# A change to a kernel

A Trainium2 kernel in raw Bass. Each change is traced through the code before it is run; then its result is given, and at the end why.

## The inputs

From the reference program:

~~~python
kernel_name = 'mk_seq_postln_d1_jaxref_r8_450cb3'
_drawn_inputs = setup_inputs
def setup_inputs(seed: int=0):
    np.random.seed(seed)
    _w = jnp.asarray
    def _L0_attn_setup():
        import jax, jax.numpy as jnp
        import numpy as np
        import math
        EMBED_DIM = 128
        NUM_HEADS = 16
        HEAD_DIM = EMBED_DIM // NUM_HEADS
        key = jax.random.key(seed)
        ks = jax.random.split(key, 5)
        B, S, D = (2, 256, EMBED_DIM)
        s = 1.0 / math.sqrt(D)
        x = jax.random.normal(ks[0], (B, S, D), dtype=jnp.float32)
        W_qkv = jax.random.normal(ks[1], (3 * D, D), dtype=jnp.float32) * s
        b_qkv = jax.random.normal(ks[2], (3 * D,), dtype=jnp.float32) * 0.01
        W_out = jax.random.normal(ks[3], (D, D), dtype=jnp.float32) * s
        b_out = jax.random.normal(ks[4], (D,), dtype=jnp.float32) * 0.01
        return {'x': x, 'W_qkv': W_qkv, 'b_qkv': b_qkv, 'W_out': W_out, 'b_out': b_out}
    _L0_attn_in = _L0_attn_setup()
    def _L0_ffn_setup():
        import jax, jax.numpy as jnp
        import numpy as np
        TOP_K = 8
        key = jax.random.key(seed)
        ks = jax.random.split(key, 6)
        B, S, D, F, E = (2, 128, 128, 64, 64)
        x = jax.random.normal(ks[0], (B, S, D), dtype=jnp.float32)
        centroids = jax.random.normal(ks[1], (E, D), dtype=jnp.float32) * 0.05
        expert_biases = jnp.zeros((E,), dtype=jnp.float32)
        Ws_up = jax.random.normal(ks[2], (D, F), dtype=jnp.float32) / np.sqrt(D)
        Ws_down = jax.random.normal(ks[3], (F, D), dtype=jnp.float32) / np.sqrt(F)
        W_up = jax.random.normal(ks[4], (E, D, F), dtype=jnp.float32) / np.sqrt(D)
        W_down = jax.random.normal(ks[5], (E, F, D), dtype=jnp.float32) / np.sqrt(F)
        return {'x': x, 'centroids': centroids, 'expert_biases': expert_biases, 'Ws_up': Ws_up, 'Ws_down': Ws_down, 'W_up': W_up, 'W_down': W_down}
    _L0_ffn_in = _L0_ffn_setup()
    _d = {'L0_attn_x': _L0_attn_in['x'], 'L0_attn_W_qkv': _L0_attn_in['W_qkv'], 'L0_attn_b_qkv': _L0_attn_in['b_qkv'], 'L0_attn_W_out': _L0_attn_in['W_out'], 'L0_attn_b_out': _L0_attn_in['b_out'], 'L0_ffn_centroids': _L0_ffn_in['centroids'], 'L0_ffn_expert_biases': _L0_ffn_in['expert_biases'], 'L0_ffn_Ws_up': _L0_ffn_in['Ws_up'], 'L0_ffn_Ws_down': _L0_ffn_in['Ws_down'], 'L0_ffn_W_up': _L0_ffn_in['W_up'], 'L0_ffn_W_down': _L0_ffn_in['W_down']}
    _x0 = _d['L0_attn_x']
    _d['L0_attn_x'] = jax.random.normal(jax.random.fold_in(jax.random.key(seed), 1), (4, 1024, 128), dtype=_x0.dtype)
    del _x0
    return _d
def setup_inputs(seed=0):
    import zlib
    import numpy as np
    out = dict(_drawn_inputs(seed))
    spreads = {'L0_ffn_expert_biases': (0.0, 0.1)}
    factors = {}
    for name, (base, spread) in spreads.items():
        noise = np.random.default_rng([zlib.crc32(name.encode()), seed]).standard_normal(out[name].shape)
        drawn = base * np.exp(spread * noise) if base else spread * noise
        out[name] = jnp.asarray(drawn.astype(out[name].dtype))
    for name, factor in factors.items():
        out[name] = (out[name] * factor).astype(out[name].dtype)
    return out
~~~

## The kernel

This version passes the check below. Parts that the changes do not touch are left out, as marked.

~~~python
import numpy as np
import concourse.bass as bass
from concourse import mybir
from contextlib import ExitStack
B, S, D, H, HD = 4, 1024, 128, 16, 8
E, F, TOPK = 64, 64, 8
T = B * S
NT = T // 128
HG = 4
NG = B * H // HG
NQT = S // 128
NPART = 3
ROWS_QK = NPART * NPART * HD
ROWS_BIAS = 2 * NQT * NPART
ROW_MAX = ROWS_QK + ROWS_BIAS
BETA = 48.0
STEPS = 2 * NQT
LAG = 2
NP_SLOTS = 4
TILES = NQT * HG
PARTS_OUT = (16 * 2 * NPART, 16 * NPART)
LOADS = 5
EPS = 1e-5
TAKEN = -3.0e38
def host_constants():
    bf16 = mybir.dt.np(mybir.dt.bfloat16)
    def parts(v):
        out, rest = [], v.astype(np.float32)
        for _ in range(NPART):
            p = rest.astype(bf16)
            out.append(p)
            rest = rest - p.astype(np.float32)
        return out
# ... lines 34 to 66 left out
def build(nc, a, out):
    f32, bf16, f16, f32r = mybir.dt.float32, mybir.dt.bfloat16, mybir.dt.float16, mybir.dt.float32r
    ALU, ACT, AX = mybir.AluOpType, mybir.ActivationFunctionType, mybir.AxisListType
    ds = bass.ds
    ctx = ExitStack()
    with ctx:
        def sb(name, shape, dt=f32):
            return ctx.enter_context(nc.sbuf_tensor(name, shape, dt))
        def ps(name, shape, dt=f32):
            return ctx.enter_context(nc.psum_tensor(name, shape, dt))
        def sem(name):
            return ctx.enter_context(nc.semaphore(name))
        q_parts = nc.dram_tensor("q_parts", [NPART, NG, HD, HG * S], bf16)
        k_parts = nc.dram_tensor("k_parts", [NG, NPART, HD, HG * S], bf16)
# ... lines 81 to 86 left out
        a_t = sb("a_t", [128, 2, 512])
        stats = sb("stats", [128, NT, 6])
        mean_var = sb("mean_var", [128, NT, 2])
# ... lines 90 to 94 left out
        def sb1(name, shape, dt=f32):
            return early.enter_context(nc.sbuf_tensor(name, shape, dt))
# ... lines 97 to 156 left out
        ring_b = ps("ring_b", [128, 2, 512])
        ring_u = ps("ring_u", [128, 2, 512])
# ... lines 159 to 178 left out
        a_free = sem("a_free")
        dve_chain = sem("dve_chain")
        max_split = sem("max_split")
        max_in = sem("max_in")
        st_full = sem("st_full")
# ... lines 184 to 189 left out
        res_ready = sem("res_ready")
        at_full = sem("at_full")
        at_sb = sem("at_sb")
        pr_full = sem("pr_full")
        pr_taken = sem("pr_taken")
        var_ready = sem("var_ready")
        std_ready = sem("std_ready")
        rstd_done = sem("rstd_done")
# ... lines 198 to 202 left out
        cent_split = sem("cent_split")
# ... lines 204 to 234 left out
        LD_CONST = 11 * 16
        N_CHUNK = NT // 4
        U_HALF = (E // 2 + 1) * 4
        DOWN_LAG = 3
# ... lines 239 to 257 left out
        def ring_list(first, last):
            return [x for s in range(STEPS) for x in ring_step(s, first, last)]
        FULL = len(ring_list(False, False))
        START = TILES + 1
        MAX_AT = 20
        def ring_base(i, first):
            return START if first else START - 1 + i * FULL
        def base_slot(first):
            return (START if first else START - 1) % 2
        def entry_of(kind, first, last):
            return ring_list(first, last).index(kind)
        LAST_ENTRY = START - 1 + (NG - 1) * FULL + len(ring_list(False, True)) + 1
        def tile_of(k):
            u, r = divmod(k, TILES // 2)
            return 4 * u + r % 4, r // 4
        def q_at(u, h, pos):
            return (u * HG + h) * 512 + pos
        def diag_index(s):
            qh, kt = divmod(s, NQT)
            return None if kt // 4 != qh else (s if qh == 0 else s - 8)
# ... lines 278 to 293 left out
            def parts_to_dram(j, parts=range(NPART)):
                b, isk = divmod(j, 2)
                if isk:
                    for c in parts:
                        sp.dma_start(k_parts[4 * b:4 * b + 4, c, :, :].rearrange("g d (h s) -> g (d h) s", h=HG),
                                     part_sb[:, 1, c, :]).then_inc(parts_out[1], 16)
                else:
                    for c in parts:
                        for u in range(2):
                            sp.dma_start(q_parts[c, 4 * b:4 * b + 4, :, 2048 * u:2048 * u + 2048].rearrange(
                                "g d (h s) -> (g d) h s", h=HG), part_sb[:, 0, c, 512 * u:512 * u + 512]
                            ).then_inc(parts_out[0], 16)
            def load_bias(n):
                sp.dma_start(k_stack[ROWS_QK:128, ds(n % 3, 1), :].rearrange("p a s -> p (a s)"),
                             a["k_rows"][ds(n % 4, 1), :, :].rearrange("a p s -> p (a s)")).then_inc(stacked, 16)
# ... lines 309 to 315 left out
            def load_stack(n):
                buf = n % 3
                sp.dma_start(k_stack[0:ROWS_QK, ds(buf, 1), :].rearrange("p a s -> p (a s)"),
                             k_parts[ds(n, 1), :, :, :].rearrange("a c d s -> a (c d) s")
                             .to_broadcast([NPART, NPART * HD, HG * S])).then_inc(stacked, 16)
                for i in range(NPART):
                    r = NPART * HD * i
                    sp.dma_start(q_stack[r:r + NPART * HD, ds(buf, 1), :].rearrange("p a s -> p (a s)"),
                                 q_parts[i:i + 1, ds(n, 1), :, :].rearrange("c a d s -> (c a) d s")
                                 .to_broadcast([NPART, HD, HG * S])).then_inc(stacked, 16)
            def load_corr(n, h):
                sp.dma_start(corr_add[:, h, 7 * 128:8 * 128],
                             a["corr_add"][ds((n % 4) * HG + h, 1), :, :].rearrange("a p k -> p (a k)")
                             ).then_inc(corr_ld[h], 16)
            def max_rows_in(n, u):
                buf = n % 3
                sp.dma_start(q_stack[ROW_MAX:ROW_MAX + NPART, ds(buf, 1), 2048 * u:2048 * u + 2048]
                             .rearrange("p a s -> p (a s)"), max_rows[:, u, :]).then_inc(max_in, 16)
# ... lines 334 to 359 left out
            def iteration(i, first, last, load):
                base = ring_base(i, first)
                sp.wait_ge(a_free, base + entry_of(("max", 1), first, last) + 1)
                sp.wait_ge(max_in, (2 * i + 1) * 16)
                max_rows_in(i, 1)
                if not last:
                    load_corr(i + 1, HG - 1)
                if load:
                    if not first:
                        sp.wait_ge(st_full, i * STEPS * HG)
                    sp.wait_ge(stacked, (i + 2) * 16 * LOADS)
                    load_bias(i + 2)
                    load_stack(i + 2)
                if not last:
                    for h in range(HG - 1):
                        if load:
                            sp.wait_ge(a_free, base + entry_of(("tile", 19 + 4 * h), first, last) + 1)
                            load_corr(i + 2, h)
                        if h == 0:
                            sp.wait_ge(a_free, base + entry_of(("max", 0), first, last) + 1)
                            sp.wait_ge(max_in, (2 * i + 2) * 16)
                            max_rows_in(i + 1, 0)
# ... lines 382 to 388 left out
            def load_pair(half, pair, par, first):
                if not first:
                    sp.wait_ge(w_split, half * (E // 2) + pair - 1)
                    sp.wait_ge(cb_full, (half * (E // 2) + pair - 1) * 4)
                sp.dma_start(w_raw[:, par, :], a["w_pairs"][ds(pair, 1), :, :].rearrange("a p n -> p (a n)")
                             ).then_inc(w_ld[par], 16)
                sp.dma_start(w_sel[:, par, :], a["select"][ds(pair, 1), :, :].rearrange("a p n -> p (a n)")
                             ).then_inc(w_ld[par], 16)
# ... lines 397 to 409 left out
        def _(pe):
# ... lines 411 to 423 left out
            def project_v(j):
                if j >= 2:
                    pe.wait_ge(v_taken, j - 1)
                pe.wait_ge(ld_x[j // 2], 16)
                for t in range(4):
                    nc.tensor.matmul(ring_u[:, j % 2, D * t:D * t + D], x_t[:, (4 * j + t) * 128:(4 * j + t + 1) * 128],
                                     w_qkv[:, 2 * D:3 * D], start=True, stop=False)
                    last = nc.tensor.matmul(ring_u[:, j % 2, D * t:D * t + D], ones[:, :], b_v[:, :],
                                            start=False, stop=True)
                last.then_inc(v_full, 1)
# ... lines 434 to 440 left out
            def tile_half(n, k, slot, half):
                qt, h = tile_of(k)
                buf = n % 3
                return nc.tensor.matmul(
                    ring_a[:, slot, 512 * half:512 * half + 512],
                    q_stack[0:ROW_MAX, ds(buf, 1), q_at(qt // 4, h, 128 * (qt % 4)):q_at(qt // 4, h, 128 * (qt % 4)) + 128]
                    .rearrange("p a s -> p (a s)"),
                    k_stack[0:ROW_MAX, ds(buf, 1), h * S + 512 * half:h * S + 512 * half + 512].rearrange("p a s -> p (a s)"),
                    start=True, stop=True)
            def transpose_attn(c, psum):
                for t in range(4):
                    last = nc.tensor.transpose(psum[:, 128 * t:128 * t + 128], attn[:, c // 2, c % 2, t, :],
                                               ident32[:, :])
                return last
            def project_out(c, psum):
                for t in range(4):
                    last = nc.tensor.matmul(psum[:, 128 * t:128 * t + 128], a_t[:, c % 2, 128 * t:128 * t + 128],
                                            w_out[:, :], start=True, stop=True)
                return last
            def units(n_tile, i, entry, kind, x, slot, first):
                def free():
                    pe.wait_ge(a_free, entry - 1)
                if kind == "tile":
                    def one():
                        free()
                        tile_half(n_tile, x, slot, 0)
                    return [one, lambda: tile_half(n_tile, x, slot, 1).then_inc(a_full, 1)]
                if kind == "max":
                    def one():
                        free()
                        g = i if x == 1 else i + 1
                        pe.wait_ge(max_split, 2 * g + x + 1)
                        nc.tensor.transpose(ring_a[0:NPART * 16, slot, 0:64].bitcast(bf16),
                                            max_parts[:, x, :, :].rearrange("p c n -> p (c n)"),
                                            ident16[:, :]).then_inc(a_full, 1)
                    return [one]
                if kind == "at":
                    def one():
                        pe.wait_ge(a_free, entry)
                        transpose_attn(x, ring_a[:, slot, 0:512]).then_inc(a_full, 1)
                    return [one]
                if kind == "pr":
                    def one():
                        pe.wait_ge(a_free, ring_base(i, first) + entry_of(("at", x), first, True) + 1)
                        project_out(x, ring_a[:, slot, 0:512]).then_inc(a_full, 1)
                    return [one]
                def one():
                    free()
                    pe.wait_ge(u_taken, 2 * i + 1 - x)
                    for t in range(4):
                        last = nc.tensor.transpose(ring_a[:, slot, 128 * t:128 * t + 128],
                                                   u_sb[:, x, 128 * t:128 * t + 128], ident32[:, :])
                    last.then_inc(a_full, 1)
                return [one]
            def p_t_v(i, s, h):
                qh, kt = divmod(s, NQT)
                if h == 0:
                    if kt == 0:
                        if not isinstance(i, int) or 2 * i + qh >= 2:
                            pe.wait_ge(u_taken, 2 * i + qh - 1)
                    if s in (0, 4):
                        pe.wait_ge(v_staged, 2 * i + s // 4 + 1)
                    if diag_index(s) is not None:
                        pe.wait_ge(diag_done, 8 * i + diag_index(s) + 1)
                if diag_index(s) is None:
                    pe.wait_ge(exp_done, (STEPS * i + s) * HG + h + 1)
                last = nc.tensor.matmul(ring_u[32 * h:32 * h + 32, qh, :], v_stage[:, kt, h, :],
                                        probs[:, s % NP_SLOTS, h, :], start=kt == 0, stop=kt == NQT - 1)
                if h == HG - 1:
                    last.then_inc(pv_done, 1)
# ... lines 511 to 515 left out
            for k in range(TILES):
# ... lines 517 to 519 left out
                if k >= 2:
                    pe.wait_ge(a_free, entry - 1)
                tile_half(0, k, entry % 2, 0)
                tile_half(0, k, entry % 2, 1).then_inc(a_full, 1)
# ... lines 524 to 527 left out
            def iteration(i, first, last):
                base, entry = ring_base(i, first), 0
                if not last:
                    pe.wait_ge(stacked, (i + 2) * 16 * LOADS)
                buf = i % 3
                for s in range(STEPS):
                    qh, kt = divmod(s, NQT)
                    work = []
                    for kind, x in ring_step(s, first, last):
                        work += units(i + 1, i, base + entry, kind, x, (base_slot(first) + entry) % 2, first)
                        entry += 1
                    if kt == 0:
                        pe.wait_ge(max_in, (2 * i + qh + 1) * 16)
                    def scores(h):
                        n = s * HG + h
                        if not (first and n < 2):
                            pe.wait_ge(exp_done, i * STEPS * HG + n - 1)
                        nc.tensor.matmul(
                            ring_b[:, h % 2, :],
                            k_stack[:, ds(buf, 1), h * S + 128 * kt:h * S + 128 * kt + 128].rearrange("p a s -> p (a s)"),
                            q_stack[:, ds(buf, 1), q_at(qh, h, 0):q_at(qh, h, 0) + 512].rearrange("p a s -> p (a s)"),
                            start=True, stop=True).then_inc(st_full, 1)
                    scores(0)
                    scores(1)
                    for h in range(HG):
                        if s >= LAG:
                            p_t_v(i, s - LAG, h)
                        elif not first:
                            p_t_v(i - 1, s - LAG + STEPS, h)
                    scores(2)
                    scores(3)
                    for call in work:
                        call()
            iteration(0, True, False)
            for i in range(1, NG - 1):
                iteration(i, False, False)
            iteration(NG - 1, False, True)
            for s in range(STEPS - LAG, STEPS):
                for h in range(HG):
                    p_t_v(NG - 1, s, h)
            units(0, NG, LAST_ENTRY - 1, "u", 1, (LAST_ENTRY - 1) % 2, False)[0]()
            pe.wait_ge(a_free, LAST_ENTRY)
            transpose_attn(N_CHUNK - 1, ring_b[:, 0, :]).then_inc(at_full, 1)
            pe.wait_ge(at_sb, 1)
            project_out(N_CHUNK - 1, ring_u[:, 0, :]).then_inc(pr_full, 1)
            pe.wait_ge(pr_taken, 1)
            pe.wait_ge(cent_split, 2)
            for c in range(N_CHUNK + 4):
                if c < N_CHUNK:
                    pe.wait_ge(normed_a, c + 1)
                    pe.wait_ge(normed_d, c + 1)
                    if c >= 2:
                        pe.wait_ge(xt_lo, c - 1)
                    for t in range(4):
                        last = nc.tensor.transpose(ring_b[:, c % 2, 128 * t:128 * t + 128], x1[:, 4 * c + t, :],
                                                   ident32[:, :])
                    last.then_inc(xt_full, 1)
                n = c - 1
                if 0 <= n < N_CHUNK:
                    pe.wait_ge(xt_lo, n + 1)
                    if n >= 2:
                        pe.wait_ge(aff_sb, n - 1)
                    tok = slice(512 * n, 512 * n + 512)
                    for m, (w, x) in enumerate(((cent_hi, x_hi), (cent_lo, x_hi), (cent_hi, x_lo))):
                        last = nc.tensor.matmul(ring_a[:, n % 2, 512:1024], w[:, :], x[:, tok], start=m == 0, stop=m == 2)
                    last.then_inc(afft_full, 1)
                n = c - 2
                if 0 <= n < N_CHUNK:
                    pe.wait_ge(aff_sb, n + 1)
                    if n >= 2:
                        pe.wait_ge(aff_taken, n - 1)
                    for t in range(4):
                        last = nc.tensor.transpose(ring_u[:, n % 2, 128 * t:128 * t + 128],
                                                   aff_t[:, n % 2, 128 * t:128 * t + 128], ident32[:, :])
                    last.then_inc(aff_full, 1)
                n = c - 4
                if n >= 0:
                    pe.wait_ge(cw_split, n + 1)
                    if n >= 2:
# ... lines 607 to 610 left out
                    last.then_inc(cwt_full, 1)
            pe.wait_ge(cwt_sb, N_CHUNK)
            def up(half, pair, par, q, skip):
                p = E // 2 if pair is None else pair
# ... lines 615 to 630 left out
            def finish(half, q):
                pe.wait_ge(acc_sb, 4 * half + q + 1)
                for t in range(4):
                    last = nc.tensor.transpose(acc[:, q, 128 * t:128 * t + 128],
                                               y_t[:, q, 128 * t:128 * t + 128], ident32[:, :])
                last.then_inc(yt_full, 1)
# ... lines 637 to 649 left out
            def pairs(half, j, first):
                for u in range(8):
                    if half and first and u < 4:
                        finish(0, u)
                    up(half, 2 * j + u // 4, u // 4, u % 4, first and half == 0 and u < 2)
                    if u >= DOWN_LAG:
                        d = u - DOWN_LAG
                        down(half, 2 * j + d // 4, d // 4, d % 4, start=first and d < 4)
                    elif not first:
                        down(half, 2 * j - 1, 1, u - DOWN_LAG + 4)
# ... lines 660 to 674 left out
        def _(act):
            scale = 1.0 / float(np.sqrt(HD))
            act.wait_ge(ld_first, 32)
            nc.scalar.mul(b_qs[:, 0:1], b_q[:, 0:1], scale).then_inc(act_chain, 1)
            nc.scalar.copy(b_qs[:, 1:2], b_q[:, 1:2]).then_inc(act_chain, 1)
            act.wait_ge(act_chain, 2)
            def take_qk(j):
# ... lines 682 to 692 left out
                act.wait_ge(act_chain, 3 + j)
                nc.scalar.copy(part_sb[:, j % 2, 0, :], qk32[:, j % 2, :]).then_inc(qk_taken, 1)
            def middle_part(j):
                if j < 2:
                    act.wait_ge(rest_d, j + 1)
                else:
                    act.wait_ge(rest_p, j - 1)
                nc.scalar.copy(part_sb[:, j % 2, 1, :], rest[:, j % 2, :]).then_inc(mid, 1)
            def take_v(j):
                b, half = divmod(j, 2)
                act.wait_ge(v_full, j + 1)
                nc.scalar.copy(v_all[:, 4 * b:4 * b + 4, 4 * half:4 * half + 4, :].rearrange("p g t c -> p t g c"),
                               ring_u[:, j % 2, :].rearrange("p (t g c) -> p t g c", t=4, g=4)).then_inc(v_taken, 1)
            take_qk(0)
            take_qk(1)
# ... lines 708 to 711 left out
            for j in range(2, 2 * B):
                take_qk(j)
                take_v(j)
                middle_part(j)
            def take_u(i, qh, done=False):
                act.wait_ge(pv_done, STEPS * i + NQT * (qh + 1))
                if not isinstance(i, int) or i > 0:
                    act.wait_ge(a_full, START - 1 + FULL * (i - 1 + qh) + entry_of(("u", qh), False, done) + 1)
                nc.scalar.copy(u_sb[:, qh, :], ring_u[:, qh, :]).then_inc(u_taken, 1)
            def iteration(i, first, last):
                for s in range(STEPS):
                    for h in range(HG):
                        n = s * HG + h
                        act.wait_ge(st_full, i * STEPS * HG + n + 1)
                        if h == 0 and not (first and s < NP_SLOTS):
                            act.wait_ge(pv_done, STEPS * i + s - NP_SLOTS + 1)
                        nc.scalar.activation(probs[:, s % NP_SLOTS, h, :], ring_b[:, h % 2, :], ACT.Exp
                                             ).then_inc(exp_done, 1)
                    if s == 2 and not first:
                        take_u(i - 1, 1)
                    if s == 10:
                        take_u(i, 0)
            act.wait_ge(low_p, 2 * B - 2)
            iteration(0, True, False)
            for i in range(1, NG - 1):
                iteration(i, False, False)
            iteration(NG - 1, False, True)
            take_u(NG - 1, 1, True)
            act.wait_ge(a_free, LAST_ENTRY)
            def std_dev(n, tiles):
                act.wait_ge(var_ready, n + 1)
                nc.scalar.activation(std[:, tiles], var_eps[:, tiles], ACT.Sqrt).then_inc(std_ready, 1)
            act.wait_ge(at_full, 1)
            nc.scalar.copy(a_t[:, (N_CHUNK - 1) % 2, :], ring_b[:, 0, :]).then_inc(at_sb, 1)
            std_dev(0, slice(0, NT))
            def norm(c):
                for t in range(4 * c, 4 * c + 2):
                    last = nc.scalar.activation(x1[:, t, :], x1[:, t, :], ACT.Identity,
                                                bias=shift[:, t:t + 1], scale=rstd[:, t:t + 1])
                last.then_inc(normed_a, 1)
            act.wait_ge(rstd_done, 1)
            norm(0)
            for c in range(N_CHUNK + 4):
                if c + 1 < N_CHUNK:
                    norm(c + 1)
                if c < N_CHUNK:
                    act.wait_ge(xt_full, c + 1)
                    nc.scalar.copy(x_hi[:, 512 * c:512 * c + 512], ring_b[:, c % 2, :]).then_inc(xt_hi, 1)
                n = c - 1
                if 0 <= n < N_CHUNK:
                    act.wait_ge(afft_full, n + 1)
                    if n >= 2:
                        act.wait_ge(aff_full, n - 1)
                    nc.scalar.activation(aff_t[:, n % 2, :], ring_a[:, n % 2, 512:1024], ACT.Identity,
                                         bias=e_bias[:, 0:1], scale=1.0).then_inc(aff_sb, 1)
                n = c - 2
                if 0 <= n < N_CHUNK:
                    act.wait_ge(aff_full, n + 1)
                    if n >= 2:
                        act.wait_ge(sel_done, n - 1)
                    nc.scalar.activation(sig[:, n % 2, :, :],
                                         ring_u[:, n % 2, :].rearrange("p (t e) -> p t e", t=4)[:, :, 0:E],
                                         ACT.Sigmoid).then_inc(sig_done, 1)
                n = c - 3
                if 0 <= n < N_CHUNK:
                    act.wait_ge(cw_done, n + 1)
                    if n >= 2:
                        act.wait_ge(cwt_full, n - 1)
                    nc.scalar.copy(cw_half[:, n % 2, :, 0:E], cw[:, n % 2, :, :]).then_inc(cw_hi_done, 1)
                n = c - 4
                if n >= 0:
# ... lines 783 to 785 left out
            def gate(unit, q):
                act.wait_ge(h_full, unit + 1)
                nc.scalar.activation(hid[:, q % 2, :], ring_b[:, q % 2, :], ACT.Silu).then_inc(h_act, 1)
            def high(unit, q, skip):
                act.wait_ge(hw_done, unit + 1)
                if not skip:
                    act.wait_ge(dn_done, unit - 3)
                nc.scalar.copy(hid_hi[:, q, :], hid_w[:, q % 2, :]).then_inc(hi_done, 1)
            def units(half, base, n, first, second=False):
                for u in range(n):
                    if second and u >= 4:
                        if u == 4:
                            act.wait_ge(rstd_done, 2)
                        norm(u - 4)
                    gate(base + u, u % 4)
                    if not (first and u == 0):
                        high(base + u - 1, (u - 1) % 4, first and half == 0 and u < 5)
            def take_acc(half, q):
                act.wait_ge(dn_done, (half + 1) * U_HALF - 3 + q)
                if half:
                    act.wait_ge(yt_full, q + 1)
                nc.scalar.copy(y_t[:, q, :], acc[:, q, :]).then_inc(acc_sb, 1)
            for half in range(2):
                if half:
                    for q in range(4):
                        take_acc(0, q)
                units(half, half * U_HALF, 8, True)
                if half:
                    std_dev(1, slice(0, 16))
                    units(half, U_HALF + 8, 8, False, True)
                with act.Fori(1 + half, E // 4) as j:
                    units(half, half * U_HALF + 8 * j, 8, False)
                units(half, half * U_HALF + 2 * E, 4, False)
                high((half + 1) * U_HALF - 1, 3, False)
            for q in range(4):
                take_acc(1, q)
            std_dev(2, slice(16, 32))
            act.wait_ge(rstd_done, 3)
            for c in range(4, 8):
                norm(c)
        @block.vector
        def _(dve):
            for j in range(2):
                dve.wait_ge(qk_taken, j + 1)
                nc.vector.tensor_tensor(rest[:, j, :], qk32[:, j, :], part_sb[:, j, 0, :],
                                        ALU.subtract).then_inc(rest_d, 1)
            for j in range(2):
# ... lines 833 to 835 left out
            def pass_a_tile(n, k, slot, entry):
                qt, h = tile_of(k)
                if k % 16 % 4 == 0:
                    dve.wait_ge(corr_ld[h], 16 * (n + 1))
                dve.wait_ge(a_full, entry + 1)
                u = qt // 4
                col = 4 * h + qt % 4
                nc.vector.tensor_tensor_reduce(
                    out=junk[:, slot, :], in0=ring_a[:, slot, :],
                    in1=corr_add[:, h, 896 - 128 * qt:896 - 128 * qt + S],
                    scale=1.0, scalar=-3.0e38, op0=ALU.add, op1=ALU.max,
                    accum_out=row_max[:, u, col:col + 1]).then_inc(a_free, 1)
            def split_max(u, chain, entries):
                dve.wait_ge(a_free, entries)
                nc.vector.tensor_scalar(max_parts[:, u, 0, :], row_max[:, u, :], -1.0, None, ALU.mult
                                        ).then_inc(dve_chain, 1)
                dve.wait_ge(dve_chain, chain + 1)
                nc.vector.scalar_tensor_tensor(max_rest[:, :], row_max[:, u, :], -1.0, max_parts[:, u, 0, :],
                                               ALU.mult, ALU.subtract).then_inc(dve_chain, 1)
                dve.wait_ge(dve_chain, chain + 2)
                nc.vector.tensor_copy(max_parts[:, u, 1, :], max_rest[:, :]).then_inc(dve_chain, 1)
                dve.wait_ge(dve_chain, chain + 3)
                nc.vector.tensor_tensor(max_parts[:, u, 2, :], max_rest[:, :], max_parts[:, u, 1, :],
                                        ALU.subtract).then_inc(max_split, 1)
            def take_max(n, u, slot, entry, wait):
                dve.wait_ge(a_full, entry + 1)
                if wait:
                    dve.wait_ge(max_in, (2 * n + u - 1) * 16)
                nc.vector.tensor_copy(max_rows[:, u, :], ring_a[0:NPART * 16, slot, 0:64].bitcast(bf16)
                                      ).then_inc(a_free, 1)
            def take_out(n, u, slot, entry, chain):
                dve.wait_ge(a_full, entry + 1)
                v = ring_a[:, slot, 0:512].rearrange("p (t h c) -> p t h c", t=4, h=HG)
                nc.vector.reciprocal(rden[:, u, :, :, :], v[:, :, :, HD:HD + 1]).then_inc(dve_chain, 1)
                dve.wait_ge(dve_chain, chain + 1)
                nc.vector.tensor_tensor(
                    attn[:, ds(n // (H // HG), 1), u, :, ds((n % (H // HG)) * HG * HD, HG * HD)]
                    .rearrange("p a t (h c) -> p (a t) h c", h=HG),
                    v[:, :, :, 0:HD], rden[:, u, :, :, :].to_broadcast([128, 4, HG, HD]), ALU.mult
                ).then_inc(a_free, 1)
            def add_rows(c, psum):
                rows = x1[:, 4 * c:4 * c + 4, :]
                return nc.vector.tensor_tensor(rows, psum.rearrange("p (t d) -> p t d", t=4), rows, ALU.add)
            def statistics(c):
                for t in range(4 * c, 4 * c + 4):
                    last = nc.vector.bn_stats(stats[:, t, :], x1[:, t, :])
                return last
            def aggregate(c):
                for t in range(4 * c, 4 * c + 4):
                    last = nc.vector.bn_aggr(mean_var[:, t, :], stats[:, t, :])
                return last
# ... lines 887 to 895 left out
            def iteration(i, first, last):
                base, entry = ring_base(i, first), 0
                chain = CH0 if first else CH0 - 1 + i * CHFULL
                for s in range(STEPS):
                    for kind, x in ring_step(s, first, last):
                        slot = (base_slot(first) + entry) % 2
                        if kind == "tile":
                            pass_a_tile(i + 1, x, slot, base + entry)
                        elif kind == "at":
                            dve.wait_ge(a_full, base + entry + 1)
                            nc.vector.tensor_copy(a_t[:, x % 2, :], ring_a[:, slot, 0:512]).then_inc(a_free, 1)
                        elif kind == "pr":
                            dve.wait_ge(res_ready, x + 1)
                            dve.wait_ge(a_full, base + entry + 1)
                            add_rows(x, ring_a[:, slot, 0:512]).then_inc(a_free, 1)
                            dve.wait_ge(a_free, base + entry + 1)
                            statistics(x).then_inc(dve_chain, 1)
                            dve.wait_ge(dve_chain, chain + 1)
                            aggregate(x).then_inc(dve_chain, 1)
                            chain = chain + 2
                        elif kind == "max":
                            take_max(i if x else i + 1, x, slot, base + entry, not (first and x == 1))
                        else:
                            take_out(i - x, x, slot, base + entry, chain)
                            chain = chain + 1
                        entry += 1
                    if not last and s % NQT == NQT - 1:
                        split_max(s // NQT, chain, base + entry)
                        chain = chain + 3
                return chain
            iteration(0, True, False)
            for i in range(1, NG - 1):
                iteration(i, False, False)
            chain = iteration(NG - 1, False, True)
            take_out(NG - 1, 1, (LAST_ENTRY - 1) % 2, LAST_ENTRY - 1, chain)
            chain += 1
            steps = [chain]
            dve.wait_ge(a_free, LAST_ENTRY)
            def link(ins):
                steps[0] += 1
                ins.then_inc(dve_chain, 1)
                dve.wait_ge(dve_chain, steps[0])
            def inverse_std(n, ts):
                variance(ts)
                newton_step(n, ts)
            def variance(ts):
                nc.vector.tensor_scalar(var_eps[:, ts], mean_var[:, ts, 1], EPS, None, ALU.add).then_inc(var_ready, 1)
            def newton_step(n, ts):
                dve.wait_ge(std_ready, n + 1)
                link(nc.vector.reciprocal(rstd0[:, ts], std[:, ts]))
                link(nc.vector.tensor_tensor(newton[:, ts], rstd0[:, ts], rstd0[:, ts], ALU.mult))
                link(nc.vector.tensor_tensor(newton2[:, ts], newton[:, ts], var_eps[:, ts], ALU.mult))
                link(nc.vector.tensor_scalar(newton[:, ts], newton2[:, ts], -0.5, 1.5, ALU.mult, ALU.add))
                link(nc.vector.tensor_tensor(rstd[:, ts], newton[:, ts], rstd0[:, ts], ALU.mult))
                nc.vector.scalar_tensor_tensor(shift[:, ts], mean_var[:, ts, 0], -1.0, rstd[:, ts], ALU.mult, ALU.mult
                                               ).then_inc(rstd_done, 1)
                dve.wait_ge(rstd_done, n + 1)
            def normalise(c):
                for t in range(4 * c + 2, 4 * c + 4):
                    last = nc.vector.tensor_scalar(x1[:, t, :], x1[:, t, :], mean_var[:, t, 0:1], rstd[:, t:t + 1],
                                                   ALU.subtract, ALU.mult)
                last.then_inc(normed_d, 1)
            def route(c):
                dve.wait_ge(aff_full, c + 1)
                dve.wait_ge(sig_done, c + 1)
                biased = ring_u[:, c % 2, :].rearrange("p (t e) -> p t e", t=4)[:, :, E:2 * E]
                for t in range(4):
                    last = nc.vector.max(top8[:, t, :], biased[:, t, :])
                link(last)
                for t in range(4):
                    last = nc.vector.match_replace(marked[:, t, :], top8[:, t, :], biased[:, t, :], TAKEN)
                last.then_inc(aff_taken, 1)
                dve.wait_ge(aff_taken, c + 1)
                if c >= 2:
                    dve.wait_ge(cw_done, c - 1)
                link(nc.vector.scalar_tensor_tensor(sel_sig[:, c % 2, :, :], marked[:, :, :], TAKEN,
                                                    sig[:, c % 2, :, :], ALU.is_equal, ALU.mult))
                link(nc.vector.tensor_reduce(wsum[:, :], sel_sig[:, c % 2, :, :], AX.X, ALU.add))
                link(nc.vector.tensor_scalar(wsum_eps[:, :], wsum[:, :], 1e-8, None, ALU.add))
                nc.vector.reciprocal(wrec[:, c % 2, :], wsum_eps[:, :]).then_inc(sel_done, 1)
            dve.wait_ge(res_ready, N_CHUNK)
            dve.wait_ge(pr_full, 1)
            add_rows(N_CHUNK - 1, ring_u[:, 0, :]).then_inc(pr_taken, 1)
            dve.wait_ge(pr_taken, 1)
            link(statistics(N_CHUNK - 1))
            link(aggregate(N_CHUNK - 1))
            inverse_std(0, slice(0, NT))
            normalise(0)
            for c in range(N_CHUNK + 2):
                if c + 1 < N_CHUNK:
                    normalise(c + 1)
                if c < N_CHUNK:
                    dve.wait_ge(xt_hi, c + 1)
                    nc.vector.tensor_tensor(x_lo[:, 512 * c:512 * c + 512], ring_b[:, c % 2, :],
                                            x_hi[:, 512 * c:512 * c + 512].bitcast(f32), ALU.subtract).then_inc(xt_lo, 1)
                n = c - 2
                if n >= 0:
                    route(n)
            def weigh(unit, cb, q):
                dve.wait_ge(h_act, unit + 1)
                if cb is None:
                    nc.vector.tensor_copy(hid_w[:, q % 2, :], hid[:, q % 2, :]).then_inc(hw_done, 1)
                else:
                    dve.wait_ge(cb_full, cb + 1)
                    nc.vector.tensor_tensor(hid_w[:, q % 2, :], ring_u[:, q % 2, :], hid[:, q % 2, :], ALU.mult
                                            ).then_inc(hw_done, 1)
            def low(unit, q):
                dve.wait_ge(hi_done, unit + 1)
                nc.vector.tensor_tensor(hid_lo[:, q, :], hid_w[:, q % 2, :], hid_hi[:, q, :].bitcast(f32),
                                        ALU.subtract).then_inc(lo_done, 1)
            def units(half, base, cb, n, first, second=False):
                for u in range(n):
                    if half and first:
                        if u < 4:
                            take_sum(u)
                        else:
                            link(statistics(u - 4))
                            link(aggregate(u - 4))
                    if second:
                        if u == 0:
                            variance(slice(0, 16))
                        elif u == 2:
                            newton_step(1, slice(0, 16))
                        elif u >= 4:
                            normalise(u - 4)
                    if not (first and u < 2):
                        dve.wait_ge(lo_done, base + u - 1)
                    weigh(base + u, None if cb is None else cb + u, u % 4)
                    if not (first and u == 0):
                        low(base + u - 1, (u - 1) % 4)
            def take_sum(n):
                dve.wait_ge(yt_full, n + 1)
                add_rows(n, acc[:, n % 4, :]).then_inc(yt_taken, 1)
                dve.wait_ge(yt_taken, n + 1)
            for half in range(2):
                units(half, half * U_HALF, half * 2 * E, 8, True)
                if half:
                    units(half, U_HALF + 8, 2 * E + 8, 8, False, True)
                with dve.Fori(1 + half, E // 4) as j:
                    units(half, half * U_HALF + 8 * j, half * 2 * E + 8 * j, 8, False)
                units(half, half * U_HALF + 2 * E, None, 4, False)
                low((half + 1) * U_HALF - 1, 3)
            for c in range(4, 8):
                take_sum(c)
                link(statistics(c))
                link(aggregate(c))
            inverse_std(2, slice(16, 32))
            for c in range(4, 8):
                normalise(c)
        @block.gpsimd
        def _(pool):
            nc.gpsimd.memset(ones[:, :], 1.0).then_inc(zeroed, 1)
            nc.gpsimd.memset(corr_add[:, :, :], 0.0).then_inc(zeroed, 1)
            nc.gpsimd.memset(v_stage[:, :, :, :], 0.0).then_inc(v_init, 1)
            pool.wait_ge(v_init, 1)
            nc.gpsimd.memset(v_stage[:, :, :, HD:HD + 1], 1.0).then_inc(v_init, 1)
# ... lines 1052 to 1061 left out
            def stage_v(i, part):
                pool.sem_inc(waited_pool, 1)
                nc.gpsimd.tensor_copy(
                    v_stage[:, 4 * part:4 * part + 4, :, 0:HD],
                    v_all[:, ds(i, 1), 4 * part:4 * part + 4, :].rearrange("p a t (h c) -> p (a t) h c", h=HG)
                ).then_inc(v_staged, 1)
# ... lines 1068 to 1071 left out
            def iteration(i, first, last):
                for s in range(STEPS):
                    if s == 5 and first:
                        pool.wait_ge(ld_res, 16 * N_CHUNK)
                        for c in range(N_CHUNK):
                            nc.gpsimd.tensor_tensor(
                                x1[:, 4 * c:4 * c + 4, :], x1[:, 4 * c:4 * c + 4, :],
                                b_out[:, :].rearrange("p (o d) -> p o d", o=1).to_broadcast([128, 4, D]),
                                ALU.add).then_inc(res_ready, 1)
                    if s == 2 and not first:
                        pool.wait_ge(pv_done, STEPS * i)
                        stage_v(i, 1)
                    if s == 14 and not last:
                        pool.wait_ge(pv_done, STEPS * i + 12)
                        stage_v(i + 1, 0)
                    d = diag_index(s)
                    if d is not None:
                        kt4 = s % 4
                        pool.wait_ge(exp_done, (STEPS * i + s + 1) * HG)
                        blk = probs[:, s % NP_SLOTS, :, 128 * kt4:128 * kt4 + 128]
                        nc.gpsimd.tensor_tensor(blk, blk, corr_mul[:, ds((i % 4) * HG, HG), :], ALU.mult
                                                ).then_inc(diag_done, 1)
# ... lines 1094 to 1096 left out
            iteration(NG - 1, False, True)
            pool.wait_ge(a_free, LAST_ENTRY)
            nc.gpsimd.tensor_copy(cent_hi[:, :], cent[:, :]).then_inc(cent_split, 1)
            pool.wait_ge(cent_split, 1)
            nc.gpsimd.tensor_tensor(cent_lo[:, :], cent[:, :], cent_hi[:, :].bitcast(f32), ALU.subtract
                                    ).then_inc(cent_split, 1)
# ... lines 1103 to 1141 left out
def kernel(L0_attn_x, L0_attn_W_qkv, L0_attn_b_qkv, L0_attn_W_out, L0_attn_b_out, L0_ffn_centroids,
# ... lines 1143 to 1155 left out
    host = {
# ... lines 1157 to 1159 left out
        "cent_t": np.tile(np.asarray(L0_ffn_centroids).T, 2),
# ... lines 1161 to 1167 left out
    for name, v in host.items():
        v = np.ascontiguousarray(v)
        arrays["in_" + name] = v
        aps[name] = nc.dram_tensor("in_" + name, v.shape, mybir.dt.from_np(v.dtype), kind="ExternalInput").ap()
    out = nc.dram_tensor("out_0", [T, D], mybir.dt.float32, kind="ExternalOutput").ap()
# ... lines 1173 to 1176 left out
~~~

## The check

Each version is built for the chip and then run in the instruction-level simulator with its race detector on. The run must end, and the outputs must be finite and agree with the reference within bounds. A version can fail by a data race, a semaphore race, a deadlock, NaN or inf, wrong values, a read of memory that it has not written, or a refusal by the build. The simulator fills memory that was never written with NaN and refuses most reads of bytes that still belong to an earlier tile.

## Change 1, to the kernel above

~~~diff
--- before.py
+++ after.py
@@ -566,12 +566,6 @@
                 for h in range(HG):
                     p_t_v(NG - 1, s, h)
             units(0, NG, LAST_ENTRY - 1, "u", 1, (LAST_ENTRY - 1) % 2, False)[0]()
-            pe.wait_ge(a_free, LAST_ENTRY)
-            transpose_attn(N_CHUNK - 1, ring_b[:, 0, :]).then_inc(at_full, 1)
-            pe.wait_ge(at_sb, 1)
-            project_out(N_CHUNK - 1, ring_u[:, 0, :]).then_inc(pr_full, 1)
-            pe.wait_ge(pr_taken, 1)
-            pe.wait_ge(cent_split, 2)
             for c in range(N_CHUNK + 4):
                 if c < N_CHUNK:
                     pe.wait_ge(normed_a, c + 1)
@@ -582,8 +576,13 @@
                         last = nc.tensor.transpose(ring_b[:, c % 2, 128 * t:128 * t + 128], x1[:, 4 * c + t, :],
                                                    ident32[:, :])
                     last.then_inc(xt_full, 1)
+                if c == 0:
+                    pe.wait_ge(a_free, LAST_ENTRY)
+                    transpose_attn(N_CHUNK - 1, ring_u[:, 0, :]).then_inc(at_full, 1)
                 n = c - 1
                 if 0 <= n < N_CHUNK:
+                    if n == 0:
+                        pe.wait_ge(cent_split, 2)
                     pe.wait_ge(xt_lo, n + 1)
                     if n >= 2:
                         pe.wait_ge(aff_sb, n - 1)
@@ -591,9 +590,14 @@
                     for m, (w, x) in enumerate(((cent_hi, x_hi), (cent_lo, x_hi), (cent_hi, x_lo))):
                         last = nc.tensor.matmul(ring_a[:, n % 2, 512:1024], w[:, :], x[:, tok], start=m == 0, stop=m == 2)
                     last.then_inc(afft_full, 1)
+                if c == 1:
+                    pe.wait_ge(at_sb, 1)
+                    project_out(N_CHUNK - 1, ring_u[:, 1, :]).then_inc(pr_full, 1)
                 n = c - 2
                 if 0 <= n < N_CHUNK:
                     pe.wait_ge(aff_sb, n + 1)
+                    if n == 1:
+                        pe.wait_ge(pr_taken, 1)
                     if n >= 2:
                         pe.wait_ge(aff_taken, n - 1)
                     for t in range(4):
@@ -736,14 +740,11 @@
             for i in range(1, NG - 1):
                 iteration(i, False, False)
             iteration(NG - 1, False, True)
-            take_u(NG - 1, 1, True)
-            act.wait_ge(a_free, LAST_ENTRY)
             def std_dev(n, tiles):
                 act.wait_ge(var_ready, n + 1)
                 nc.scalar.activation(std[:, tiles], var_eps[:, tiles], ACT.Sqrt).then_inc(std_ready, 1)
-            act.wait_ge(at_full, 1)
-            nc.scalar.copy(a_t[:, (N_CHUNK - 1) % 2, :], ring_b[:, 0, :]).then_inc(at_sb, 1)
-            std_dev(0, slice(0, NT))
+            std_dev(0, slice(0, NT - 4))
+            take_u(NG - 1, 1, True)
             def norm(c):
                 for t in range(4 * c, 4 * c + 2):
                     last = nc.scalar.activation(x1[:, t, :], x1[:, t, :], ACT.Identity,
@@ -753,10 +754,15 @@
             norm(0)
             for c in range(N_CHUNK + 4):
                 if c + 1 < N_CHUNK:
+                    if c + 1 == N_CHUNK - 1:
+                        act.wait_ge(rstd_done, 2)
                     norm(c + 1)
                 if c < N_CHUNK:
                     act.wait_ge(xt_full, c + 1)
                     nc.scalar.copy(x_hi[:, 512 * c:512 * c + 512], ring_b[:, c % 2, :]).then_inc(xt_hi, 1)
+                if c == 0:
+                    act.wait_ge(at_full, 1)
+                    nc.scalar.copy(a_t[:, (N_CHUNK - 1) % 2, :], ring_u[:, 0, :]).then_inc(at_sb, 1)
                 n = c - 1
                 if 0 <= n < N_CHUNK:
                     act.wait_ge(afft_full, n + 1)
@@ -764,6 +770,8 @@
                         act.wait_ge(aff_full, n - 1)
                     nc.scalar.activation(aff_t[:, n % 2, :], ring_a[:, n % 2, 512:1024], ACT.Identity,
                                          bias=e_bias[:, 0:1], scale=1.0).then_inc(aff_sb, 1)
+                if c == 1:
+                    std_dev(1, slice(NT - 4, NT))
                 n = c - 2
                 if 0 <= n < N_CHUNK:
                     act.wait_ge(aff_full, n + 1)
@@ -795,7 +803,7 @@
                 for u in range(n):
                     if second and u >= 4:
                         if u == 4:
-                            act.wait_ge(rstd_done, 2)
+                            act.wait_ge(rstd_done, 3)
                         norm(u - 4)
                     gate(base + u, u % 4)
                     if not (first and u == 0):
@@ -811,7 +819,7 @@
                         take_acc(0, q)
                 units(half, half * U_HALF, 8, True)
                 if half:
-                    std_dev(1, slice(0, 16))
+                    std_dev(2, slice(0, 16))
                     units(half, U_HALF + 8, 8, False, True)
                 with act.Fori(1 + half, E // 4) as j:
                     units(half, half * U_HALF + 8 * j, 8, False)
@@ -819,8 +827,8 @@
                 high((half + 1) * U_HALF - 1, 3, False)
             for q in range(4):
                 take_acc(1, q)
-            std_dev(2, slice(16, 32))
-            act.wait_ge(rstd_done, 3)
+            std_dev(3, slice(16, 32))
+            act.wait_ge(rstd_done, 4)
             for c in range(4, 8):
                 norm(c)
         @block.vector
@@ -927,10 +935,7 @@
             for i in range(1, NG - 1):
                 iteration(i, False, False)
             chain = iteration(NG - 1, False, True)
-            take_out(NG - 1, 1, (LAST_ENTRY - 1) % 2, LAST_ENTRY - 1, chain)
-            chain += 1
             steps = [chain]
-            dve.wait_ge(a_free, LAST_ENTRY)
             def link(ins):
                 steps[0] += 1
                 ins.then_inc(dve_chain, 1)
@@ -973,13 +978,11 @@
                 link(nc.vector.tensor_reduce(wsum[:, :], sel_sig[:, c % 2, :, :], AX.X, ALU.add))
                 link(nc.vector.tensor_scalar(wsum_eps[:, :], wsum[:, :], 1e-8, None, ALU.add))
                 nc.vector.reciprocal(wrec[:, c % 2, :], wsum_eps[:, :]).then_inc(sel_done, 1)
-            dve.wait_ge(res_ready, N_CHUNK)
-            dve.wait_ge(pr_full, 1)
-            add_rows(N_CHUNK - 1, ring_u[:, 0, :]).then_inc(pr_taken, 1)
-            dve.wait_ge(pr_taken, 1)
-            link(statistics(N_CHUNK - 1))
-            link(aggregate(N_CHUNK - 1))
-            inverse_std(0, slice(0, NT))
+            dve.wait_ge(st_full, NG * STEPS * HG)
+            inverse_std(0, slice(0, NT - 4))
+            take_out(NG - 1, 1, (LAST_ENTRY - 1) % 2, LAST_ENTRY - 1, steps[0])
+            steps[0] += 1
+            dve.wait_ge(a_free, LAST_ENTRY)
             normalise(0)
             for c in range(N_CHUNK + 2):
                 if c + 1 < N_CHUNK:
@@ -988,6 +991,13 @@
                     dve.wait_ge(xt_hi, c + 1)
                     nc.vector.tensor_tensor(x_lo[:, 512 * c:512 * c + 512], ring_b[:, c % 2, :],
                                             x_hi[:, 512 * c:512 * c + 512].bitcast(f32), ALU.subtract).then_inc(xt_lo, 1)
+                if c == 1:
+                    dve.wait_ge(pr_full, 1)
+                    add_rows(N_CHUNK - 1, ring_u[:, 1, :]).then_inc(pr_taken, 1)
+                    dve.wait_ge(pr_taken, 1)
+                    link(statistics(N_CHUNK - 1))
+                    link(aggregate(N_CHUNK - 1))
+                    inverse_std(1, slice(NT - 4, NT))
                 n = c - 2
                 if n >= 0:
                     route(n)
@@ -1015,7 +1025,7 @@
                         if u == 0:
                             variance(slice(0, 16))
                         elif u == 2:
-                            newton_step(1, slice(0, 16))
+                            newton_step(2, slice(0, 16))
                         elif u >= 4:
                             normalise(u - 4)
                     if not (first and u < 2):
@@ -1039,7 +1049,7 @@
                 take_sum(c)
                 link(statistics(c))
                 link(aggregate(c))
-            inverse_std(2, slice(16, 32))
+            inverse_std(3, slice(16, 32))
             for c in range(4, 8):
                 normalise(c)
         @block.gpsimd
~~~

### Trace

1. The diff, hunk by hunk.
 - PE tail: the tail's transpose, projection and waits on `a_free`, `at_sb`, `pr_taken` and `cent_split` leave the place before the chunk loop. The transpose goes to c=0 and writes `ring_u[:, 0]` (was `ring_b[:, 0]`). `cent_split` is waited at n=0. The projection goes to c=1 and writes `ring_u[:, 1]`. `pr_taken` is waited before the affinity transpose of n=1.
 - ACT: `std_dev(0, slice(0, NT - 4))` now runs before `take_u(NG - 1, 1, True)`. The `a_free` wait goes. The `a_t` copy moves to c=0, `std_dev(1, ...)` to c=1, and chunk 7's `norm` waits `rstd_done` 2. Later indices become 2, 3 and 4.
 - DVE: a `st_full` wait and `inverse_std(0, slice(0, NT - 4))` come before the last `take_out`. Chunk 7's add, statistics, aggregate and `inverse_std(1, ...)` move to c=1. The `res_ready` wait goes. Later indices shift by one.

2. Counts of `var_ready`, `std_ready` and `rstd_done`. On DVE the order is `inverse_std(0)`, `inverse_std(1)`, `newton_step(2)` preceded by `variance(slice(0, 16))`, then `inverse_std(3)`. On ACT it is `std_dev` 0, 1, 2, 3, waiting `var_ready` 1 to 4. `rstd_done` reaches 1, 2, 3, 4. ACT waits 1 before norm(0), 2 before norm(7), 3 in the second half, and 4 last. The counts agree.

3. Can the early `std_dev(0)` deadlock? ACT arrives after its last exp and waits `var_ready` 1. DVE waits `st_full` = NG*STEPS*HG = 16*16*4 = 1024, which PE reaches in the last step without needing `take_u(15, 1)`. DVE then publishes `var_ready`, ACT answers `std_ready`, and ACT goes on to `take_u`. PE's "u" unit waits `u_taken` 32, which that `take_u` supplies, and DVE's `take_out` follows. No cycle.

4. Does the interleaved chunk 7 deadlock?
 - c=0: PE does xt(0) after `normed_a` and `normed_d` 1, then waits `a_free` LAST_ENTRY, already met by `take_out`, and raises `at_full`. ACT copies x_hi(0) and then `a_t`, raising `at_sb`.
 - c=1: PE needs `normed_a` 2 and `normed_d` 2, which `norm(1)` and `normalise(1)` give before their c=0 copies. It then does the n=0 affinity matmul (`cent_split` 2, `xt_lo` 1), waits `at_sb`, and raises `pr_full`. DVE does x_lo(1), meets `pr_full`, adds, and publishes `var_ready` 2. ACT, after aff_t(0), does `std_dev(1)`.
 - c=3 on PE, n=1: `pr_taken` 1 is already up.
 - c=6 on ACT: `rstd_done` 2 is already up, and DVE's `normalise(7)` follows its own `inverse_std(1)`. No cycle.

5. PSUM banks. Is `ring_u[:, 0]` free at c=0? `take_u(15, 0)` read it; PE's "u" unit waited `u_taken` 32. Its next writer, the n=0 transpose at c=2, comes after PE's wait on `at_sb`. `ring_u[:, 1]` was read by `take_u(15, 1)`, covered by the same 32; the n=1 transpose waits `pr_taken`. `ring_b[:, 0]` at c=0 follows `normed_a` 1, after every ACT exp. Closed. `a_t[:, 1]` is rewritten for chunk 7; chunk 5's projection was read out by DVE before `a_free` LAST_ENTRY, which PE waited before `at_full`. Closed as well.

6. x1 of chunk 7: is Pool's bias add ordered before `add_rows(7)` without `res_ready` 8? Chunk 6's projection waits only `res_ready` 7. Pool's later diagonal products, and `cent_split`, which PE waits before `pr_full`, follow it in Pool's queue. The Trainium skill says ScalarE, VectorE and GpSimd queues are strict FIFO but also that a Pool core may run ahead of other cores. Each later 128-partition Pool instruction needs every core's share, so its completion follows every core's earlier share. This looks ordered in effect, though more thinly than before.

7. mean_var of tiles 0 to 27: which wait orders the last `aggregate` before `variance`? The ring's pr branch does:
 `statistics(x).then_inc(dve_chain, 1)`, `dve.wait_ge(dve_chain, chain + 1)`, `aggregate(x).then_inc(dve_chain, 1)`, `chain = chain + 2`.
 The wait covers statistics only. The aggregate's own increment, chain+2, is waited by whatever chained instruction comes next. Before the change that was the tail's `take_out`, with `dve.wait_ge(dve_chain, chain + 1)`, and then the links.

8. What follows the last aggregate now? `ring_step` is left out, so the order is taken from dependencies. Chunk 6 is batch 3, half 0, and reads `attn[:, 3, 0, ...]`. That is complete only after `take_out(15, 0)`, which follows ACT's `take_u(i, 0)` at s=10 of the last iteration. So at 6 comes after that entry, and pr 6 after at 6 by its `a_free` wait. The other take_out of that iteration is for group 14 and needs only the `take_u` at s=2. `split_max` is skipped when `last`. Since pr 6 must precede the tail, which holds only chunk 7, the chained tail of the iteration is expected to end with a pr entry, whose aggregate nobody in the ring waits for.

9. The next DVE instructions are then `dve.wait_ge(st_full, NG * STEPS * HG)` and, through `inverse_std(0, slice(0, NT - 4))`, `variance`:
 `nc.vector.tensor_scalar(var_eps[:, ts], mean_var[:, ts, 1], EPS, None, ALU.add)`.
 It reads `mean_var[:, 24:28, 1]`, which aggregate(6) has just written. Does `st_full` imply the aggregate? It is raised by PE's score matmuls, which wait `exp_done`, `stacked` and `max_in`; none waits on this aggregate's `dve_chain`. The first `link` in `newton_step` waits a `dve_chain` total that includes the aggregate, but only after `variance` has been issued.

10. Does program order on VectorE suffice? The Trainium skill's VectorE page states that the DRAIN does not make a same-engine read-after-write safe, and that without a semaphore stale data was measured. One intervening DVE op would remove it on the chip, but the four `bn_aggr` are consecutive and the last, tile 27, is directly followed by `variance`; a wait is no intervening op. Nothing else closes the pair, and the kernel guards each such DVE pair elsewhere with `link`.

11. The remaining new reads are guarded: `shift` reads `mean_var` after the links, and chunk 7's aggregate at c=1 is linked before `inverse_std(1)`. Operands are legal: transposes and matmuls write fp32 PSUM, and each DVE op takes one PSUM input.

12. Weighing: counts, banks and progress hold. The unwaited read of `mean_var` after the last ring aggregate holds on every schedule, given the dependency order of step 8, and comes first. The removed `res_ready` wait is a lesser possibility of the same kind. A data race is forecast.

Verdict before the run: it fails with a data race (chance of passing: 17 in 100).

### Result

The version failed with a data race.

~~~text
RaceCondition: Single-core race (core 0)
READ(mean_var) without proper synchronization with prior op WRITE(mean_var) which is DVE instruction #1317, but this READ is only synchronized with DVE instructions through #1316.
Prior Instruction I-12098 : DVE BNStatsAggregate wait:S[dve_chain]>=140 out=[dt.float32@mean_var_set+48:[[64, 128], [1, 2]]] in=[dt.float32@stats_set+144:[[192, 128], [1, 6]]] 
Current Instruction I-12103 : DVE TensorScalarPtr wait:S[st_full]>=1024 out=[dt.float32@var_eps_set:[[32, 128], [1, 28]]] in=[dt.float32@mean_var_set+1:[[64, 128], [2, 28]], 0.00001] op0=AluOpType.add reverse0=False op1=AluOpType.bypass reverse1=False apply_transpose=False is_tensor_scalar_addr=False is_scalar_tensor_tensor=False is_tensor_tensor_scan=False negate_second_output=False  update:S[var_ready]++1
~~~

## Trying a fix

Steps 7 to 9 found this fault: `BNStatsAggregate` #1317 writes tile 24 of `mean_var` after `dve_chain` 140, and `variance` reads 28 tiles behind only `st_full` 1024. The repair waits for the aggregate's own increment, which is the count `steps[0]`, before `var_eps` is computed.

~~~diff
--- before.py
+++ after.py
@@ -980,4 +980,5 @@
                 nc.vector.reciprocal(wrec[:, c % 2, :], wsum_eps[:, :]).then_inc(sel_done, 1)
             dve.wait_ge(st_full, NG * STEPS * HG)
+            dve.wait_ge(dve_chain, steps[0])
             inverse_std(0, slice(0, NT - 4))
             take_out(NG - 1, 1, (LAST_ENTRY - 1) % 2, LAST_ENTRY - 1, steps[0])
~~~

`steps[0]` is the count returned by the last `iteration`, and it includes the increment on the last of the four aggregates, so all of `mean_var` for tiles 0 to 27 is complete. Every counted increment is already issued by VectorE, so no deadlock arises and no total changes. The remaining risk is a fault hidden until now: the missing `res_ready` wait, or buffers in left-out lines that share memory. The printed orders look closed, so passing is likely. Chance of passing: 84 in 100.

The patched version passed the check.

The run confirms that one wait for `steps[0]` clears the race, and that the removed `res_ready` wait is no fault for the checker; the patched version was not run on a chip. The patch cures the fault. It takes back no part of the change: the added wait is for data that `variance` reads. A wait after `aggregate(x)` in the `pr` branch would also do, but would put that wait into every `pr` entry.

## Why change 1 failed

In the passing kernel the tail's `take_out` waited for a `dve_chain` total that included the last ring aggregate, and further links followed before `variance`. The change moved `variance` ahead of them.

The rule comes from the message and from the VectorE page of the Trainium skill: program order on VectorE does not make a read after write safe without a semaphore. Chip harm is unclear. That page says one intervening DVE op removed the measured hazard. Tile 24 has three aggregates behind it, while tile 27 directly precedes the read, and the `st_full` wait may give it time (not run).

The trace in hindsight. The forecast was right, for the right cause. Steps 7 to 9 decided it. Step 10 names tile 27 as the exposed write; the message names the first of the same four, and both are unordered for the checker. One clause of step 10 is too narrow: the kernel guards such DVE pairs not only with `link` but also with direct waits, as in `split_max`.

Step 8 rested on the left-out `ring_step` and derived from dependencies that chunk 6 comes last; the message bears that out. Step 6's doubt, the removed `res_ready` wait, is also present in the patched version, so the checker accepts it; the pass settles nothing for the chip. The patched version likewise supports steps 2 to 5 on counts, progress and banks, in the simulator.

To carry over. When a same-engine consumer on VectorE is moved earlier, find which later wait had covered the producer's final increment, and check that the new position still waits for that increment, directly or through a semaphore raised only after it, and not merely for an unrelated one.
